# Phase 1 dt path: full-width PE transpose of the biased dt projection, and the waits that hand the shared transpose bank to the x transposes

A Trainium2 kernel in raw Bass, reviewed for correctness before it was run.

## The reference

~~~python
import numpy as np
import jax
import jax.numpy as jnp
def _softmax(x, axis=-1):
    return jax.nn.softmax(x, axis=axis)
def _gelu(x):
    return jax.nn.gelu(x, approximate=True)
def _silu(x):
    return jax.nn.silu(x)
def _sigmoid(x):
    return jax.nn.sigmoid(x)
def _layernorm(x, axis=-1, eps=1e-05):
    m = jnp.mean(x, axis=axis, keepdims=True)
    v = jnp.var(x, axis=axis, keepdims=True)
    return (x - m) / jnp.sqrt(v + eps)
def _scatter_add(tgt, idx, src, axis=0):
    return tgt.at[idx].add(src)
def _segment_sum(src, seg, n):
    return jax.ops.segment_sum(src, seg, n)
kernel_name = 'mk_seq_preln_d1_jaxref_r2_e9754b'
def setup_inputs(seed: int=0):
    np.random.seed(seed)
    _w = jnp.asarray
    def _L0_attn_setup():
        import jax, jax.numpy as jnp
        import numpy as np
        import math
        DIM_MODEL = 512
        DIM_STATE = 128
        DIM_CONV = 4
        EXPAND = 2
        DIM_HEAD = 64
        NGROUPS = 1
        CHUNK = 128
        DIM_INNER = EXPAND * DIM_MODEL
        DIM_SSD = DIM_INNER
        NHEAD = DIM_SSD // DIM_HEAD
        D_IN_PROJ = 2 * DIM_INNER + 2 * NGROUPS * DIM_STATE + NHEAD
        CONV_DIM = DIM_SSD + 2 * NGROUPS * DIM_STATE
        EPS = 1e-05
        def _ssd(x, dt, A, Bm, Cm):
            b, L, h, p = x.shape
            n = Bm.shape[-1]
            c = L // CHUNK
            xc = x.reshape(b, c, CHUNK, h, p)
            dtc = dt.reshape(b, c, CHUNK, h)
            Bc = Bm.reshape(b, c, CHUNK, n)
            Cc = Cm.reshape(b, c, CHUNK, n)
            a = dtc * A
            A_cs = jnp.cumsum(a, axis=2)
            Lmat = jnp.exp(A_cs[:, :, :, None, :] - A_cs[:, :, None, :, :])
            causal = jnp.tril(jnp.ones((CHUNK, CHUNK), bool))
            Lmat = jnp.where(causal[None, None, :, :, None], Lmat, 0.0)
            CB = jnp.einsum('bcin,bcjn->bcij', Cc, Bc)
            scores = CB[..., None] * Lmat * dtc[:, :, None, :, :]
            y = jnp.einsum('bcijh,bcjhp->bcihp', scores, xc)
            decay_end = jnp.exp(A_cs[:, :, -1:, :] - A_cs)
            states = jnp.einsum('bcjh,bcjn,bcjhp->bchpn', dtc * decay_end, Bc, xc)
            chunk_decay = jnp.exp(A_cs[:, :, -1, :])
            def step(carry, inp):
                s, d = inp
                return (carry * d[:, :, None, None] + s, carry)
            init = jnp.zeros((b, h, p, n), x.dtype)
            _, prevs = jax.lax.scan(step, init, (jnp.moveaxis(states, 1, 0), jnp.moveaxis(chunk_decay, 1, 0)))
            prevs = jnp.moveaxis(prevs, 0, 1)
            y = y + jnp.einsum('bcin,bchpn->bcihp', Cc, prevs) * jnp.exp(A_cs)[..., None]
            return y.reshape(b, L, h, p)
        key = jax.random.key(seed)
        ks = jax.random.split(key, 8)
        B, L = (2, 2048)
        u = jax.random.normal(ks[0], (B, L, DIM_MODEL), dtype=jnp.float32)
        in_proj_w = jax.random.normal(ks[1], (D_IN_PROJ, DIM_MODEL), dtype=jnp.float32) / np.sqrt(DIM_MODEL)
        conv_w = jax.random.normal(ks[2], (CONV_DIM, DIM_CONV), dtype=jnp.float32) / np.sqrt(DIM_CONV)
        conv_b = jnp.zeros((CONV_DIM,), jnp.float32)
        dt = jnp.exp(jax.random.uniform(ks[3], (NHEAD,)) * (math.log(0.1) - math.log(0.001)) + math.log(0.001))
        dt_bias = dt + jnp.log(-jnp.expm1(-dt))
        A_log = jnp.log(jax.random.uniform(ks[4], (NHEAD,), minval=1.0, maxval=16.0))
        D = jnp.ones((NHEAD,), jnp.float32)
        norm_w = jnp.ones((DIM_SSD,), jnp.float32)
        out_proj_w = jax.random.normal(ks[5], (DIM_MODEL, DIM_INNER), dtype=jnp.float32) / np.sqrt(DIM_INNER)
        return dict(u=u, in_proj_w=in_proj_w, conv_w=conv_w, conv_b=conv_b, dt_bias=dt_bias, A_log=A_log, D=D, norm_w=norm_w, out_proj_w=out_proj_w)
    _L0_attn_in = _L0_attn_setup()
    def _L0_ffn_setup():
        import jax, jax.numpy as jnp
        import numpy as np
        def _bitlinear(x, w_latent):
            scale = jax.lax.stop_gradient(jnp.clip(jnp.mean(jnp.abs(w_latent), axis=1, keepdims=True), 1e-05, None))
            tern = jnp.clip(jnp.round(w_latent / scale), -1.0, 1.0)
            w = w_latent + jax.lax.stop_gradient(tern - w_latent)
            return x @ (w * scale).T
        key = jax.random.key(seed)
        ks = jax.random.split(key, 6)
        dim, hidden, rank = (512, 2048, 16)
        B, S = (4, 2048)
        x = jax.random.normal(ks[0], (B, S, dim), dtype=jnp.float32)
        w_fc = 0.02 * jax.random.normal(ks[1], (hidden, dim), dtype=jnp.float32)
        w_proj = 0.02 * jax.random.normal(ks[2], (dim, hidden), dtype=jnp.float32)
        u = 0.02 * jax.random.normal(ks[3], (hidden, rank), dtype=jnp.float32)
        v = 0.02 * jax.random.normal(ks[4], (rank, dim), dtype=jnp.float32)
        fast_b = jax.random.normal(ks[5], (rank, rank), dtype=jnp.float32)
        gate = jnp.float32(0.05)
        return {'x': x, 'fast_b': fast_b, 'w_fc': w_fc, 'w_proj': w_proj, 'u': u, 'v': v, 'gate': gate}
    _L0_ffn_in = _L0_ffn_setup()
    _d = {'L0_attn_u': _L0_attn_in['u'], 'L0_attn_in_proj_w': _L0_attn_in['in_proj_w'], 'L0_attn_conv_w': _L0_attn_in['conv_w'], 'L0_attn_conv_b': _L0_attn_in['conv_b'], 'L0_attn_dt_bias': _L0_attn_in['dt_bias'], 'L0_attn_A_log': _L0_attn_in['A_log'], 'L0_attn_D': _L0_attn_in['D'], 'L0_attn_norm_w': _L0_attn_in['norm_w'], 'L0_attn_out_proj_w': _L0_attn_in['out_proj_w'], 'L0_ffn_fast_b': _L0_ffn_in['fast_b'], 'L0_ffn_w_fc': _L0_ffn_in['w_fc'], 'L0_ffn_w_proj': _L0_ffn_in['w_proj'], 'L0_ffn_u': _L0_ffn_in['u'], 'L0_ffn_v': _L0_ffn_in['v'], 'L0_ffn_gate': _L0_ffn_in['gate']}
    _x0 = _d['L0_attn_u']
    _d['L0_attn_u'] = jax.random.normal(jax.random.fold_in(jax.random.key(seed), 1), (2, 4096, 512), dtype=_x0.dtype)
    del _x0
    return _d
def reference(L0_attn_u, L0_attn_in_proj_w, L0_attn_conv_w, L0_attn_conv_b, L0_attn_dt_bias, L0_attn_A_log, L0_attn_D, L0_attn_norm_w, L0_attn_out_proj_w, L0_ffn_fast_b, L0_ffn_w_fc, L0_ffn_w_proj, L0_ffn_u, L0_ffn_v, L0_ffn_gate):
    def _L0_attn_ref(u, in_proj_w, conv_w, conv_b, dt_bias, A_log, D, norm_w, out_proj_w):
        import jax, jax.numpy as jnp
        import numpy as np
        import math
        DIM_MODEL = 512
        DIM_STATE = 128
        DIM_CONV = 4
        EXPAND = 2
        DIM_HEAD = 64
        NGROUPS = 1
        CHUNK = 128
        DIM_INNER = EXPAND * DIM_MODEL
        DIM_SSD = DIM_INNER
        NHEAD = DIM_SSD // DIM_HEAD
        D_IN_PROJ = 2 * DIM_INNER + 2 * NGROUPS * DIM_STATE + NHEAD
        CONV_DIM = DIM_SSD + 2 * NGROUPS * DIM_STATE
        EPS = 1e-05
        def _ssd(x, dt, A, Bm, Cm):
            b, L, h, p = x.shape
            n = Bm.shape[-1]
            c = L // CHUNK
            xc = x.reshape(b, c, CHUNK, h, p)
            dtc = dt.reshape(b, c, CHUNK, h)
            Bc = Bm.reshape(b, c, CHUNK, n)
            Cc = Cm.reshape(b, c, CHUNK, n)
            a = dtc * A
            A_cs = jnp.cumsum(a, axis=2)
            Lmat = jnp.exp(A_cs[:, :, :, None, :] - A_cs[:, :, None, :, :])
            causal = jnp.tril(jnp.ones((CHUNK, CHUNK), bool))
            Lmat = jnp.where(causal[None, None, :, :, None], Lmat, 0.0)
            CB = jnp.einsum('bcin,bcjn->bcij', Cc, Bc)
            scores = CB[..., None] * Lmat * dtc[:, :, None, :, :]
            y = jnp.einsum('bcijh,bcjhp->bcihp', scores, xc)
            decay_end = jnp.exp(A_cs[:, :, -1:, :] - A_cs)
            states = jnp.einsum('bcjh,bcjn,bcjhp->bchpn', dtc * decay_end, Bc, xc)
            chunk_decay = jnp.exp(A_cs[:, :, -1, :])
            def step(carry, inp):
                s, d = inp
                return (carry * d[:, :, None, None] + s, carry)
            init = jnp.zeros((b, h, p, n), x.dtype)
            _, prevs = jax.lax.scan(step, init, (jnp.moveaxis(states, 1, 0), jnp.moveaxis(chunk_decay, 1, 0)))
            prevs = jnp.moveaxis(prevs, 0, 1)
            y = y + jnp.einsum('bcin,bchpn->bcihp', Cc, prevs) * jnp.exp(A_cs)[..., None]
            return y.reshape(b, L, h, p)
        b, L, _ = u.shape
        zxbcdt = u @ in_proj_w.T
        z = zxbcdt[..., :DIM_SSD]
        xBC = zxbcdt[..., DIM_SSD:DIM_SSD + CONV_DIM]
        dt_raw = zxbcdt[..., DIM_SSD + CONV_DIM:]
        xp = jnp.pad(xBC, ((0, 0), (DIM_CONV - 1, 0), (0, 0)))
        xconv = conv_b + sum((conv_w[:, k] * xp[:, k:k + L, :] for k in range(DIM_CONV)))
        xBC = jax.nn.silu(xconv)
        x = xBC[..., :DIM_SSD]
        Bm = xBC[..., DIM_SSD:DIM_SSD + DIM_STATE]
        Cm = xBC[..., DIM_SSD + DIM_STATE:]
        dt = jax.nn.softplus(dt_raw + dt_bias)
        A = -jnp.exp(A_log)
        xh = x.reshape(b, L, NHEAD, DIM_HEAD)
        y = _ssd(xh, dt, A, Bm, Cm) + xh * D[:, None]
        y = y.reshape(b, L, DIM_SSD)
        y = y * jax.nn.silu(z)
        y = y * jax.lax.rsqrt(jnp.mean(y * y, axis=-1, keepdims=True) + EPS) * norm_w
        return y @ out_proj_w.T
    def _L0_ffn_ref(x, fast_b, w_fc, w_proj, u, v, gate):
        import jax, jax.numpy as jnp
        import numpy as np
        def _bitlinear(x, w_latent):
            scale = jax.lax.stop_gradient(jnp.clip(jnp.mean(jnp.abs(w_latent), axis=1, keepdims=True), 1e-05, None))
            tern = jnp.clip(jnp.round(w_latent / scale), -1.0, 1.0)
            w = w_latent + jax.lax.stop_gradient(tern - w_latent)
            return x @ (w * scale).T
        h = _bitlinear(x, w_fc) + gate * (x @ v.T @ fast_b.T @ u.T)
        r = jnp.maximum(h, 0.0)
        return _bitlinear(r * r, w_proj)
    x = L0_attn_u
    x = x + _L0_attn_ref(_layernorm(x, axis=-1), L0_attn_in_proj_w, L0_attn_conv_w, L0_attn_conv_b, L0_attn_dt_bias, L0_attn_A_log, L0_attn_D, L0_attn_norm_w, L0_attn_out_proj_w)
    x = x + _L0_ffn_ref(_layernorm(x, axis=-1), L0_ffn_fast_b, L0_ffn_w_fc, L0_ffn_w_proj, L0_ffn_u, L0_ffn_v, L0_ffn_gate)
    return x
_drawn_inputs = setup_inputs
def setup_inputs(seed=0):
    import zlib
    import numpy as np
    out = dict(_drawn_inputs(seed))
    spreads = {'L0_attn_conv_b': (0.0, 0.1), 'L0_attn_D': (1.0, 0.2), 'L0_attn_norm_w': (1.0, 0.2)}
    factors = {'L0_ffn_fast_b': 8.0, 'L0_ffn_u': 8.0, 'L0_ffn_v': 8.0}
    for name, (base, spread) in spreads.items():
        noise = np.random.default_rng([zlib.crc32(name.encode()), seed]).standard_normal(out[name].shape)
        drawn = base * np.exp(spread * noise) if base else spread * noise
        out[name] = jnp.asarray(drawn.astype(out[name].dtype))
    for name, factor in factors.items():
        out[name] = (out[name] * factor).astype(out[name].dtype)
    return out
~~~

## The kernel before

This version deadlocked:

~~~text
DeadlockException: Deadlock detected!
simulate(): machine quiescent with 13 timeline(s) still parked — deadlock:
  core 0 I-197: parked on SemWait { wait: SyncWait { sync_type: semaphore, id: 156, ant_name: Some("y_ready"), wait_mode: sem_ge_imm, wait_value: Some(63), wait_reg: None }, receive_overhead_ns: 0 }
  core 0 I-2475: parked on SemWait { wait: SyncWait { sync_type: semaphore, id: 119, ant_name: Some("dt_v"), wait_mode: sem_ge_imm, wait_value: Some(33), wait_reg: None }, receive_overhead_ns: 12 }
  core 0 I-304: parked on SemWait { wait: SyncWait { sync_type: semaphore, id: 136, ant_name: Some("x_tok_ready"), wait_mode: sem_ge_imm, wait_value: Some(160), wait_reg: None }, receive_overhead_ns: 8 }
  core 0 I-3527: parked on SemWait { wait: SyncWait { sync_type: semaphore, id: 135, ant_name: Some("xT_ps"), wait_mode: sem_ge_imm, wait_value: Some(156), wait_reg: None }, receive_overhead_ns: 8 }
  core 0 I-3529: parked on DeviceAcquire { device: Engine { engine: Activation, component: WAIT_STAGE }, role: OTHER, parts: DeviceParts { mask: 65535, mode: 0 } }
  core 0 I-3531: parked on DeviceAcquire { device: Engine { engine: Activation, component: WAIT_STAGE }, role: OTHER, parts: DeviceParts { mask: 65535, mode: 0 } }
  core 0 I-3533: parked on DeviceAcquire { device: Engine { engine: Activation, component: WAIT_STAGE }, role: OTHER, parts: DeviceParts { mask: 65535, mode: 0 } }
[cut]
~~~

Parts that the change does not touch are left out, as marked.

~~~python
from contextlib import ExitStack
import concourse.bass as bass
from concourse import mybir
P = 128
F32 = mybir.dt.float32
F32R = mybir.dt.float32r
ALU = mybir.AluOpType
ACT = mybir.ActivationFunctionType
BATCH = 2
SEQ = 4096
DM = 512
KD = DM // P
HEADS = 16
HD = 64
DI = HEADS * HD
NST = 128
TAPS = 4
HIST = TAPS - 1
MX = (DI + 2 * NST) // P
PAIRS = MX // 2
HID = 2048
MF = HID // P
MI = DI // P
RANK = 16
TOK = 256
CH = TOK // P
UNITS = BATCH * SEQ // TOK
ITERS = UNITS // 2
LN_EPS = 1e-5
QUAD = 4
NQ = HEADS // QUAD
W_ZX = 2 * DI + 2 * NST
W_ALL = W_ZX + HEADS
Z0, X0, DT0 = 0, DI, W_ZX
G2 = DI // 512
LR = 80
# ... lines 37 to 39 left out
class Unit:
    def __init__(self, it, b):
        self.it, self.b = it, b
        self.n = it * 2 + b
    def back(self, k):
        return Unit(self.it - k // 2, self.b) if k % 2 == 0 else Unit(
            self.it - (k - self.b + 1) // 2, 1 - self.b)
    def ahead(self, k):
        return Unit(self.it + (self.b + k) // 2, (self.b + k) % 2)
    def exists(self):
        return not isinstance(self.n, int) or 0 <= self.n < UNITS
def wait(eng, signal, unit, k):
    value = unit.n * signal.per_unit + k
    if isinstance(value, int) and value <= 0:
        return
    eng.wait_ge(signal.sem, value)
# ... lines 56 to 63 left out
def mm3(pe, out, parts_l, parts_r, first=True, last=True):
    n = len(parts_l[0])
    combos = [(0, 0), (0, 1), (1, 0)]
    ins = None
    for k in range(n):
        for j, (a, b) in enumerate(combos):
            ins = pe.matmul(out, parts_l[a][k], parts_r[b][k],
                            start=first and k == 0 and j == 0, stop=last and k == n - 1 and j == 2)
    return ins
def inverse_root(pool, out, mean_square, eps_t, power_t, unit, added, ready):
# ... lines 74 to 76 left out
def phase1(nc, x, w_in, conv_w, conv_b, dt_bias, a_log, d_skip, ident_d, tri_d, yg):
    with ExitStack() as ctx:
        def sb(name, shape, dt=F32):
            return ctx.enter_context(nc.sbuf_tensor(name, shape, dt))
        def ps(name):
            return ctx.enter_context(nc.psum_tensor(name, [P, 512], F32))
        def sem(name):
            return ctx.enter_context(nc.semaphore(name))
# ... lines 85 to 96 left out
        x_tok = sb("x_tok", [P, 2, CH, DI])
        zs = sb("zs", [P, 2, CH, DI])
        e_buf = sb("e_buf", [P, 2, QUAD, P])
        xdt = sb("xdt", [P, DI])
        xdd = sb("xdd", [P, DI])
        xd = sb("xd", [P, DI])
        y = sb("y", [P, 2, DI])
        state = sb("state", [P, 2, DI])
        cbm = sb("cbm", [P, 2, P])
        ident = sb("ident", [P, P])
        tri = sb("tri", [P, P])
        ones = sb("ones", [P, P])
        sel = sb("sel", [48, HEADS], F32R)
        acsT = sb("acsT", [48, 2, TOK], F32R)
        st = sb("st", [P, 2, CH, 6])
        mv = sb("mv", [P, 2, CH, 2])
        rstd = sb("rstd", [P, 2, CH])
        eps_t = sb("eps_t", [P, CH])
        pace = sb("pace", [P, 1])
        power_t = sb("power_t", [P, CH])
        v = sb("v", [P, 2, CH, HEADS])
        nabs = sb("nabs", [P, 2, CH, HEADS])
        ex = sb("ex", [P, 2, CH, HEADS])
        ln1p = sb("ln1p", [P, 2, CH, HEADS])
        dt = sb("dt", [P, 2, CH, HEADS])
        a = sb("a", [P, 2, CH, HEADS])
        cum = sb("cum", [P, 2, 3, CH, HEADS])
        ecum = sb("ecum", [P, 2, 3, CH, HEADS])
        neg_a = sb("neg_a", [P, 1, HEADS])
        bias_dt = sb("bias_dt", [HEADS, 1])
        vT = sb("vT", [HEADS, TOK])
        d_b = sb("d_b", [P, HEADS])
        cw = sb("cw", [P, MX, TAPS])
        cb = sb("cb", [P, MX])
        ps_t = ps("ps_t")
        ps_x = [ps(f"ps_x{i}") for i in range(2)]
        ps_b = [ps(f"ps_b{i}") for i in range(2)]
        ps_y = [ps(f"ps_y{i}") for i in range(2)]
        ps_i = ps("ps_i")
        w_load = [sem(f"w_load{i}") for i in range(2)]
        c_load = sem("c_load")
        w_hi_done = sem("w_hi_done")
        w_lo_done = sem("w_lo_done")
        setup = sem("setup")
        setup_act = sem("setup_act")
        def stage(k):
            t = x_tok if k % 2 == 0 else zs
            return t[:, :, :, :].rearrange("p b c d -> p (b c d)")[:, 0:W_ALL]
        with nc.Block() as block:
            @block.sync
            def _(sp):
                for k in range(KD):
                    if k >= 2:
                        sp.wait_ge(w_lo_done, k - 1)
                    sp.dma_start(stage(k), w_in[k * P:(k + 1) * P, :]).then_inc(w_load[k % 2], 16)
                sp.dma_start(ident[:, :], ident_d).then_inc(c_load, 16)
                sp.dma_start(tri[:, :], tri_d).then_inc(c_load, 16)
                sp.dma_start(neg_a[:, 0, :], a_log.partition_broadcast(P)).then_inc(c_load, 16)
                sp.dma_start(bias_dt[:, :], dt_bias.unsqueeze(1)).then_inc(c_load, 16)
                sp.dma_start(d_b[:, :], d_skip.partition_broadcast(P)).then_inc(c_load, 16)
                sp.dma_start(cw[:, :, :], conv_w.rearrange("(m p) k -> p m k", p=P)).then_inc(c_load, 16)
                sp.dma_start(cb[:, :], conv_b.rearrange("(m p) -> p m", p=P),
                             allow_slow_non_contiguous=True).then_inc(c_load, 16)
            @block.scalar
            def _(act):
                for k in range(KD):
                    act.wait_ge(w_load[k % 2], 16 * (k // 2 + 1))
                    act.activation(w_hi[:, k, :], stage(k), ACT.Copy).then_inc(w_hi_done, 1)
                act.wait_ge(c_load, 16 * 7)
                act.activation(neg_a[:, 0, :], neg_a[:, 0, :], ACT.Exp).then_inc(setup_act, 1)
            @block.vector
            def _(dve):
                dve.memset(state[:, :, :], 0.0).then_inc(setup, 1)
                dve.memset(raw[:, :, :, 0:HIST], 0.0).then_inc(setup, 1)
                dve.memset(ones[:, :], 1.0).then_inc(setup, 1)
                dve.memset(acsT[:, :, :].bitcast(F32), 0.0).then_inc(setup, 1)
                dve.memset(sel[:, :].bitcast(F32), 0.0).then_inc(setup, 1)
                dve.memset(eps_t[:, :], LN_EPS).then_inc(setup, 1)
                dve.memset(power_t[:, :], -0.5).then_inc(setup, 1)
                dve.wait_ge(setup, 7)
                for k in range(KD):
                    dve.wait_ge(w_hi_done, k + 1)
                    dve.tensor_tensor(w_lo[:, k, :], stage(k), w_hi[:, k, :].bitcast(F32),
                                      ALU.subtract).then_inc(w_lo_done, 1)
                dve.wait_ge(c_load, 16 * 7)
                dve.tensor_copy(sel[0:HEADS, :], ident[0:HEADS, 0:HEADS]).then_inc(setup, 1)
                dve.tensor_copy(sel[32:32 + HEADS, :], ident[32:32 + HEADS, 32:32 + HEADS]).then_inc(setup, 1)
                dve.wait_ge(setup_act, 1)
                dve.tensor_scalar(neg_a[:, 0, :], neg_a[:, 0, :], -1.0, None, ALU.mult).then_inc(setup, 1)
        x_loaded = [sig(f"x_loaded{b}", 8) for b in range(2)]
        ln_step = sig("ln_step", 4)
        rstd_eps = sig("rstd_eps", 1)
        rstd_ready = sig("rstd_ready", 1)
        xn_ready = sig("xn_ready", 2)
        xnT_ps = sig("xnT_ps", 2)
        hi_ready = sig("hi_ready", 2)
        lo_ready = sig("lo_ready", 2)
        dt_ps = sig("dt_ps", 1)
        dt_vT = sig("dt_vT", 1)
        vT_ps = sig("vT_ps", 1)
        dt_v = sig("dt_v", 1)
        dt_nabs = sig("dt_nabs", 1)
        dt_ex = sig("dt_ex", 1)
        dt_ln = sig("dt_ln", 1)
        dt_ready = sig("dt_ready", 1)
        a_ready = sig("a_ready", 1)
        cum_ps = sig("cum_ps", 1)
        cum_step = sig("cum_step", 4)
        cum_ready = sig("cum_ready", 1)
        ecum_ready = sig("ecum_ready", 1)
# ... lines 207 to 212 left out
        xT_ps = sig("xT_ps", PAIRS)
        x_tok_ready = sig("x_tok_ready", PAIRS)
        z_ps = sig("z_ps", CH * G2)
        zs_ready = sig("zs_ready", CH * G2)
# ... lines 217 to 237 left out
        X_ORDER = [("dt", 0), ("z", 0), ("z", 1), ("z", 2), ("z", 3), ("x", 0), ("x", 1), ("x", 2),
                   ("cum", 0), ("x", 3), ("x", 4)]
        NX = len(X_ORDER)
        X_FREED = {"dt": dt_vT, "x": tap_ready, "cum": cum_ready, "z": zs_ready}
        XT_BANK = [ps_t, ps_b[0], ps_b[1], ps_t, ps_b[0]]
        def x_bank(u, use):
            return ps_x[(u.b * NX + X_ORDER.index(use)) % 2]
        with nc.Block() as block:
            @block.sync
            def _(sp):
                def load(u):
                    if u.exists():
                        wait(sp, xn_ready, u.back(2), CH)
                        sp.dma_start(x_in[:, u.b, :, :], x_v[u.b, u.it]).then_inc(x_loaded[u.b].sem, 16)
                def step(u):
                    load(u.ahead(2))
                    for c in range(CH):
                        wait(sp, y_ready, u, c + 1)
                        sp.dma_start(yg_v[u.b, u.it, c], y[:, c, :]).then_inc(y_stored[c].sem, 16)
                for n in range(2):
                    load(Unit(0, 0).ahead(n))
                over_units(sp, step)
                for c in range(CH):
                    sp.wait_ge(y_stored[c].sem, 16 * UNITS)
            @block.gpsimd
            def _(pool):
                def ln_root(u):
                    if u.exists():
                        wait(pool, ln_step, u, 4)
                        wait(pool, xn_ready, u.back(2), CH)
                        inverse_root(pool, rstd[:, u.b, :], mv[:, u.b, :, 1], eps_t[:, :],
                                     power_t[:, :], u, rstd_eps, rstd_ready)
                def step(u):
                    for c in range(CH):
                        if c == 1:
                            ln_root(u.ahead(2))
                        if c == 0:
                            wait(pool, x_tok_ready, u, PAIRS)
                        wait(pool, y_skip, u, c)
                        pool.tensor_tensor(
# ... lines 278 to 285 left out
            def _(pe):
                def x_free(u, use):
                    j = X_ORDER.index(use) - 2
                    w = u if j >= 0 else u.back(1)
                    kind, i = X_ORDER[j % NX]
                    wait(pe, X_FREED[kind], w, i + 1)
                def transpose_xn(u):
                    if not u.exists():
                        return
                    for c in range(CH):
                        wait(pe, xn_ready, u, c + 1)
                        if c == 0:
                            wait(pe, x_tok_ready, u.back(2), 4)
                        else:
                            wait(pe, lo_ready, u, c)
                        for k in range(KD):
                            ins = pe.transpose(ps_t[:, k * P:(k + 1) * P], xn[:, c, k * P:(k + 1) * P],
                                               ident[:, :])
                        ins.then_inc(xnT_ps.sem, 1)
                def xn_parts(c0, n):
                    return [[t[:, k, c0:c0 + n] for k in range(KD)] for t in (xnT_hi, xnT_lo)]
                def w_parts(c0, n):
                    return [[t[:, k, c0:c0 + n] for k in range(KD)] for t in (w_hi, w_lo)]
                def project_dt(u):
                    x_free(u, ("dt", 0))
                    wait(pe, lo_ready, u, CH)
                    mm3(pe, x_bank(u, ("dt", 0))[0:HEADS, 0:TOK], w_parts(DT0, HEADS),
                        xn_parts(0, TOK)).then_inc(dt_ps.sem, 1)
                def transpose_dt(u):
                    wait(pe, dt_vT, u, 1)
                    for c in range(CH):
                        ins = pe.transpose(ps_t[:, c * HEADS:(c + 1) * HEADS], vT[:, c * P:(c + 1) * P],
                                           ident[0:HEADS, 0:HEADS])
                    ins.then_inc(vT_ps.sem, 1)
                def project_x(u, i):
                    x_free(u, ("x", i))
                    bank = x_bank(u, ("x", i))
                    for m in (2 * i, 2 * i + 1):
                        ins = mm3(pe, bank[:, (m % 2) * TOK:(m % 2 + 1) * TOK],
                                  w_parts(X0 + m * P, P), xn_parts(0, TOK))
                    ins.then_inc(x_ps.sem, 1)
                def cumulate(u):
                    x_free(u, ("cum", 0))
                    wait(pe, a_ready, u, 1)
                    bank = x_bank(u, ("cum", 0))
                    a_u = a[:, u.b, :, :].rearrange("p c h -> p (c h)")
                    pe.matmul(bank[:, 0:CH * HEADS], tri[:, :], a_u, start=True, stop=True)
                    pe.matmul(bank[:, 32:32 + CH * HEADS], ones[:, :], a_u, start=True, stop=True)
                    for c in range(CH):
                        ins = pe.matmul(bank[0:HEADS, (c + 1) * P:(c + 2) * P], a[:, u.b, c, :], tri[:, :],
                                        start=True, stop=True)
                    ins.then_inc(cum_ps.sem, 1)
                def project_z(u, i):
                    x_free(u, ("z", i))
                    c, g = divmod(i, G2)
                    mm3(pe, x_bank(u, ("z", i))[:, :], xn_parts(c * P, P),
                        w_parts(Z0 + g * 512, 512)).then_inc(z_ps.sem, 1)
                def transpose_x(u, i):
                    bank = XT_BANK[i]
                    if i == 0:
                        wait(pe, dt_v, u.ahead(1), 1)
                    elif i < 3:
                        wait(pe, seg_ready, u, i)
                    else:
                        wait(pe, x_tok_ready, u, i - 2)
                    wait(pe, xc_ready, u, i + 1)
                    if i < PAIRS - 1:
                        for c in range(CH):
                            for m in range(2):
                                o = (c * 2 + m) * P
                                ins = pe.transpose(bank[:, o:o + P], acc[:, 2 * i + m, c * P:(c + 1) * P],
                                                   ident[:, :])
                    else:
                        for c in range(CH):
                            ins = pe.transpose(bank[:, c * P:(c + 1) * P], bcT[:, u.b, 0, c * P:(c + 1) * P],
                                               ident[:, :])
                    ins.then_inc(xT_ps.sem, 1)
                def y_bank(c, i):
                    return ps_y[(c * 5 + i) % 2]
                def c_dot_b(u, c):
                    if c == 0:
                        wait(pe, xc_ready, u, PAIRS)
                    wait(pe, st_added, u, G2 * c - 1)
                    s = slice(c * P, (c + 1) * P)
                    pe.matmul(y_bank(c, 0)[:, 0:P], bcT[:, u.b, 0, s], bcT[:, u.b, 1, s],
                              start=True, stop=True).then_inc(cb_ps.sem, 1)
                def broadcast(u, c, q):
                    if not u.exists():
                        return
                    wait(pe, seg_ready, u, c * NQ + q - 1)
                    if c == 0 and q == 0:
                        wait(pe, cum_ready, u, 1)
                    if c == 0 and q == 2:
                        wait(pe, x_tok_ready, u, PAIRS)
                    for h in range(QUAD):
                        ins = pe.matmul(ps_b[q % 2][:, h * P:(h + 1) * P],
# ... lines 382 to 384 left out
                def off_diagonal(u, c, g):
                    wait(pe, st_added, u.back(1 + 1), 2 * G2) if c == 0 else None
                    wait(pe, st_added, u, G2 * c)
                    if g == 1:
# ... lines 389 to 392 left out
                def new_state(u, c, g):
                    wait(pe, y_off, u, G2 * c + g + 1)
                    wait(pe, xdd_ready, u, c + 1)
                    if c == 0 and g == 0:
                        wait(pe, x_tok_ready, u, PAIRS)
                    pe.matmul(y_bank(c, 3 + g)[:, :], b_tok[:, u.b, c, :], xdd[:, g * 512:(g + 1) * 512],
                              start=True, stop=True).then_inc(st_ps.sem, 1)
# ... lines 400 to 428 left out
                def step(u):
                    n = u.ahead(1)
                    more = n.exists()
                    if more:
                        project_dt(n)
# ... lines 434 to 452 left out
                    if more:
                        broadcast(n, 0, 0)
                        broadcast(n, 0, 1)
                        transpose_xn(n.ahead(1))
                u0 = Unit(0, 0)
                transpose_xn(u0)
# ... lines 459 to 468 left out
                broadcast(u0, 0, 1)
                transpose_xn(u0.ahead(1))
                over_units(pe, step)
            @block.scalar
            def _(act):
                def xn_high(u):
                    if not u.exists():
                        return
                    for c in range(CH):
                        wait(act, xnT_ps, u, c + 1)
                        wait(act, x_ps, u.back(1), PAIRS)
                        act.activation(xnT_hi[:, :, c * P:(c + 1) * P],
                                       ps_t[:, :].rearrange("p (k t) -> p k t", k=KD),
                                       ACT.Copy).then_inc(hi_ready.sem, 1)
                def softplus(u):
# ... lines 484 to 490 left out
                def raw_copy(u, i):
                    wait(act, x_ps, u, i + 1)
                    wait(act, hist_done, u.back(2), 1)
                    act.activation(raw[:, u.b, 2 * i:2 * i + 2, HIST:HIST + TOK],
                                   x_bank(u, ("x", i))[:, :].rearrange("p (m t) -> p m t", m=2),
                                   ACT.Copy).then_inc(raw_ready.sem, 1)
                    wait(act, xT_ps, u.back(1), min(i + 1, 4))
                    if i == 4:
                        wait(act, xc_ready, u.back(1), PAIRS)
                    for s in range(2):
                        m = 2 * i + s
                        ins = act.activation(acc[:, m, :], x_bank(u, ("x", i))[:, s * TOK:(s + 1) * TOK],
                                             ACT.Identity, bias=cb[:, m:m + 1],
                                             scale=cw[:, m, TAPS - 1:TAPS])
# ... lines 505 to 510 left out
                def x_tok_copy(u, i):
                    wait(act, xT_ps, u, i + 1)
                    if i < PAIRS - 1:
                        act.activation(x_tok[:, u.b, :, i * 256:(i + 1) * 256],
                                       XT_BANK[i][:, :].rearrange("p (c d) -> p c d", c=CH),
                                       ACT.Copy).then_inc(x_tok_ready.sem, 1)
                    else:
                        act.activation(b_tok[:, u.b, :, :],
                                       XT_BANK[i][:, 0:CH * P].rearrange("p (c d) -> p c d", c=CH),
                                       ACT.Copy).then_inc(x_tok_ready.sem, 1)
                def silu_z(u, i):
                    c, g = divmod(i, G2)
                    wait(act, z_ps, u, i + 1)
                    wait(act, y_ready, u.back(2), CH)
                    act.activation(zs[:, u.b, c, g * 512:(g + 1) * 512], x_bank(u, ("z", i))[:, :],
                                   ACT.Silu).then_inc(zs_ready.sem, 1)
                def decay(u, c, q):
                    if not u.exists():
                        return
                    wait(act, bc_ps, u, c * NQ + q + 1)
# ... lines 531 to 539 left out
                def step(u):
                    n = u.ahead(1)
                    more = n.exists()
                    for i in range(PAIRS):
                        silu_x(u, i)
                        if i:
                            x_tok_copy(u, i - 1)
                        if more and i < CH * G2:
                            silu_z(n, i)
                    x_tok_copy(u, 4)
# ... lines 550 to 564 left out
                    if more:
# ... lines 566 to 568 left out
                        decay(n, 0, 1)
                        xn_high(n.ahead(1))
                u0 = Unit(0, 0)
                xn_high(u0)
# ... lines 573 to 580 left out
                decay(u0, 0, 1)
                xn_high(u0.ahead(1))
                over_units(act, step)
            @block.vector
            def _(dve):
# ... lines 586 to 589 left out
                def statistics(u):
                    if not u.exists():
                        return
                    b = u.b
                    dve.wait_ge(x_loaded[b].sem, (u.it + 1) * 16)
                    for c in range(CH):
                        dve.bn_stats(st[:, b, c, :], x_in[:, b, c, :]).then_inc(ln_step.sem, 1)
                    wait(dve, ln_step, u, CH)
                    dve.memset(pace[:, :], 0.0)
                    for c in range(CH):
                        dve.bn_aggr(mv[:, b, c, :], st[:, b, c, :]).then_inc(ln_step.sem, 1)
                def normalise(u):
                    if not u.exists():
                        return
                    b = u.b
                    wait(dve, rstd_ready, u, 1)
                    wait(dve, xnT_ps, u.back(1), CH)
                    for c in range(CH):
                        dve.tensor_scalar(xn[:, c, :], x_in[:, b, c, :], mv[:, b, c, 0:1],
                                          rstd[:, b, c:c + 1], ALU.subtract, ALU.mult
                                          ).then_inc(xn_ready.sem, 1)
                def xn_low(u):
                    if not u.exists():
                        return
                    for c in range(CH):
                        wait(dve, hi_ready, u, c + 1)
                        dve.tensor_tensor(xnT_lo[:, :, c * P:(c + 1) * P],
                                          ps_t[:, :].rearrange("p (k t) -> p k t", k=KD),
                                          xnT_hi[:, :, c * P:(c + 1) * P].bitcast(F32), ALU.subtract
                                          ).then_inc(lo_ready.sem, 1)
                def dt_bias(u):
                    wait(dve, dt_ps, u, 1)
                    dve.tensor_scalar(vT[:, :], x_bank(u, ("dt", 0))[0:HEADS, 0:TOK], bias_dt[:, 0:1], None,
                                      ALU.add).then_inc(dt_vT.sem, 1)
                def dt_first(u):
                    b = u.b
                    wait(dve, vT_ps, u, 1)
                    dve.tensor_copy(v[:, b], ps_t[:, 0:CH * HEADS].rearrange("p (c h) -> p c h", c=CH)
                                    ).then_inc(dt_v.sem, 1)
                    wait(dve, dt_v, u, 1)
                    dve.scalar_tensor_tensor(nabs[:, b], v[:, b], -1.0, v[:, b], ALU.mult, ALU.min
                                             ).then_inc(dt_nabs.sem, 1)
                def dt_second(u):
                    b = u.b
                    wait(dve, dt_ln, u, 1)
                    dve.scalar_tensor_tensor(dt[:, b], v[:, b], 0.0, ln1p[:, b], ALU.max, ALU.add
                                             ).then_inc(dt_ready.sem, 1)
                    wait(dve, dt_ready, u, 1)
                    dve.tensor_tensor(a[:, b], dt[:, b], neg_a[:, :, :].to_broadcast([P, CH, HEADS]),
                                      ALU.mult).then_inc(a_ready.sem, 1)
                def cum_copy(u):
                    b = u.b
                    bank = x_bank(u, ("cum", 0))
                    acs = bank[:, 0:CH * HEADS].rearrange("p (c h) -> p c h", c=CH)
                    tot = bank[:, 32:32 + CH * HEADS].rearrange("p (c h) -> p c h", c=CH)
                    accT = bank[0:HEADS, P:P + TOK]
                    wait(dve, cum_ps, u, 1)
                    dve.tensor_copy(cum[:, b, 0], acs).then_inc(cum_step.sem, 1)
                    dve.tensor_copy(acsT[0:HEADS, b, :], accT).then_inc(cum_step.sem, 1)
                    dve.tensor_copy(cum[:, b, 2], tot).then_inc(cum_step.sem, 1)
                    wait(dve, cum_step, u, 1)
                    dve.tensor_tensor(cum[:, b, 1], tot, cum[:, b, 0], ALU.subtract
                                      ).then_inc(cum_step.sem, 1)
                    wait(dve, cum_step, u, 2)
                    dve.tensor_tensor(acsT[32:32 + HEADS, b, :], accT, acsT[0:HEADS, b, :].bitcast(F32),
                                      ALU.subtract).then_inc(cum_ready.sem, 1)
                def convolve(u, i):
                    b = u.b
# ... lines 658 to 673 left out
                def prepare(u, c):
# ... lines 675 to 680 left out
                    if c == 0:
                        wait(dve, x_tok_ready, u, PAIRS)
                        wait(dve, ecum_ready, u, 1)
                    dve.tensor_tensor(heads(xdt[:, :]), heads(x_tok[:, b, c, :]), per_head(dt[:, b, c, :]),
                                      ALU.mult).then_inc(xdt_ready.sem, 1)
                    wait(dve, xdt_ready, u, c + 1)
# ... lines 687 to 747 left out
                def step(u):
                    n = u.ahead(1)
                    more = n.exists()
                    if more:
                        dt_bias(n)
# ... lines 753 to 757 left out
                    def fill0(k):
                        if not more:
                            return
                        if k == 0:
                            statistics(n.ahead(1))
                        elif k == 1:
                            convolve(n, 0)
                        else:
                            dt_second(n)
                    def fill1(k):
                        if not more:
                            return
                        if k == 0:
                            convolve(n, 1)
                        elif k == 1:
                            normalise(n.ahead(1))
                            cum_copy(n)
                        else:
# ... lines 776 to 778 left out
                    if more:
                        xn_low(n.ahead(1))
                u0 = Unit(0, 0)
                statistics(u0)
# ... lines 783 to 786 left out
                dt_second(u0)
                statistics(u0.ahead(1))
                for i in range(3):
                    convolve(u0, i)
                cum_copy(u0)
                normalise(u0.ahead(1))
                xn_low(u0.ahead(1))
                over_units(dve, step)
def phase2(nc, x, yg, norm_w, w_out, w_fc, w_proj, u_t, v_lr, fast_bt, gate, ident_d, out):
    with ExitStack() as ctx:
        def sb(name, shape, dt=F32):
            return ctx.enter_context(nc.sbuf_tensor(name, shape, dt))
        def sem(name):
            return ctx.enter_context(nc.semaphore(name))
# ... lines 801 to 822 left out
        sfc = sb("sfc", [P, MF])
        ident = sb("ident2", [P, P])
        ones = sb("ones2", [P, P])
        nw = sb("nw", [P, MI])
# ... lines 827 to 839 left out
        banks = [ctx.enter_context(nc.psum_tensor(f"q{i}", [P, 512], F32)) for i in range(8)]
# ... lines 841 to 870 left out
        LR_STEPS = 10
        with nc.Block() as block:
            @block.sync
            def _(sp):
                sp.dma_start(ident[:, :], ident_d).then_inc(const_in, 16)
                sp.dma_start(gate_b[:, :], gate.partition_broadcast(P)).then_inc(const_in, 16)
                sp.dma_start(vr[:, :], v_lr).then_inc(const_in, 16)
# ... lines 878 to 940 left out
            def _(dve):
# ... lines 942 to 967 left out
                for j in range(4):
                    dve.wait_ge(col_ps, j + 1)
                    dve.tensor_scalar(sfc[:, 4 * j:4 * j + 4],
                                      banks[4 + j][:, :].rearrange("p (i t) -> p i t", i=4)[:, :, 0],
                                      2.0, None, ALU.mult).then_inc(col_read, 1)
                dve.wait_ge(lr_in, 16 * 2)
                dve.wait_ge(const_in, 16 * 5)
                dve.wait_ge(zeroed, 3)
                for h in range(2):
# ... lines 977 to 982 left out
                    dve.wait_ge(lr_step, n + 2)
                    dve.tensor_scalar(u_half[h], u_half[h], 0.5, None, ALU.mult).then_inc(lr_step, 1)
                    dve.wait_ge(lr_step, n + 3)
                    dve.tensor_copy(lr_u[0:RANK, cols], u_half[h])
# ... lines 987 to 997 left out
                dve.wait_ge(tern_done, 8)
                dve.tensor_scalar(so[:, :], so[:, :], 2.0, None, ALU.mult).then_inc(half_done, 1)
                dve.wait_ge(wo_in, 16)
                for m in range(MI):
# ... lines 1002 to 1039 left out
        with nc.Block() as block:
            @block.sync
            def _(sp):
                def load(u):
                    if not u.exists():
                        return
                    wait(sp, yT_ps, u.back(2), 4)
                    wait(sp, rms_step, u.back(2), 4)
                    sp.dma_start(y_in[:, u.b], y_v[u.it, u.b]).then_inc(y_loaded[u.b].sem, 16)
                    wait(sp, out_ready, u.back(2), CH)
                    sp.dma_start(x1[:, u.b], x_v[u.it, u.b]).then_inc(xr_loaded[u.b].sem, 16)
                def step(u):
# ... lines 1052 to 1061 left out
            def _(pool):
                def roots(u):
                    if not u.exists():
                        return
                    wait(pool, rms_step, u, 8)
                    wait(pool, x1_ready, u.back(2), CH)
                    inverse_root(pool, rms[:, u.b, :], msq[:, u.b, :], eps_t[:, :], power_t[:, :],
                                 u, rms_eps, rms_ready)
                    wait(pool, ln_step, u, 4)
                    wait(pool, xn_ready, u.back(2), CH)
                    inverse_root(pool, rstd[:, u.b, :], mv[:, u.b, :, 1], eps_t[:, :], power_t[:, :],
                                 u, rstd_eps, rstd_ready)
# ... lines 1074 to 1076 left out
            def _(pe):
                def parts(hi, lo, n, c0, w):
                    return [[t[:, k, c0:c0 + w] for k in range(n)] for t in (hi, lo)]
                def transpose_y(u, i):
                    if i == 0:
                        pe.wait_ge(y_loaded[u.b].sem, (u.it + 1) * 16)
                    if i < 2:
                        wait(pe, xT_lo_ready, u.back(1), i + 1)
                    else:
                        wait(pe, yT_lo_ready, u, i - 1)
# ... lines 1087 to 1093 left out
                def project_out(u, c):
                    if c == 0:
                        wait(pe, yT_lo_ready, u, 4)
                        wait(pe, zl_ready, u.back(1), 1)
                    else:
                        wait(pe, x1_ready, u.back(1), c + 1)
                    mm3(pe, ps_o[c][:, :], parts(yT_hi, yT_lo, MI, c * P, P),
                        parts(wo_hi, wo_lo, MI, 0, DM)).then_inc(o_ps.sem, 1)
# ... lines 1102 to 1126 left out
                def down(u, c):
                    wait(pe, scaled, u.back(1), c + 1)
                    for f in range(MF):
                        if c == 0 and f % 2 == 0:
# ... lines 1131 to 1161 left out
            def _(act):
                def y_high(u, i):
                    wait(act, yT_ps, u, i + 1)
                    wait(act, o_ps, u.back(1), CH)
                    act.activation(flat(yT_hi[:, 2 * i:2 * i + 2, :]), ps_t[i % 2][:, :], ACT.Copy
                                   ).then_inc(yT_hi_ready.sem, 1)
                def x_high(u, c):
                    wait(act, xT_ps, u, c + 1)
                    wait(act, up_ps, u.back(1), MF // 2)
                    act.activation(xnT_hi[:, :, c * P:(c + 1) * P],
                                   ps_t[c][:, :].rearrange("p (k t) -> p k t", k=KD),
# ... lines 1173 to 1200 left out
            def _(dve):
# ... lines 1202 to 1232 left out
                def normalise(u):
# ... lines 1234 to 1241 left out
                    wait(dve, rstd_ready, u, 1)
                    wait(dve, xT_ps, u.back(1), CH)
                    for c in range(CH):
                        dve.tensor_scalar(xn[:, c, :], x1[:, b, c, :], mv[:, b, c, 0:1],
# ... lines 1246 to 1261 left out
                def split_squares(u, i):
                    wait(dve, sq_ready, u, i + 1)
                    if i == 0:
                        wait(dve, down_ps, u.back(1), CH)
                    dve.tensor_copy(r_hi[:, 2 * i:2 * i + 2, :], r[:, i % 2]).then_inc(r_hi_ready.sem, 1)
                    wait(dve, r_hi_ready, u, i + 1)
# ... lines 1268 to 1307 left out
def kernel(**inputs):
# ... lines 1309 to 1336 left out
    for name, value in data.items():
        value = np.ascontiguousarray(value)
        data[name] = value
        d[name] = nc.dram_tensor(f"{name}_dram", list(value.shape), mybir.dt.from_np(value.dtype),
                                 kind="ExternalInput").ap()
    yg = nc.dram_tensor("gated_dram", [BATCH, SEQ, DI], F32, kind="Internal").ap()
    out = nc.dram_tensor("out_dram", [BATCH, SEQ, DM], F32, kind="ExternalOutput").ap()
# ... lines 1344 to 1350 left out
~~~

## The change

The dt projection is produced as heads by tokens, biased into `vT`, and turned to tokens by heads on the PE through `ps_t`. This version pads `vT` to 128 zeroed partitions, so the turn is an ordinary 128×128 transpose with the full identity. The reader then picks the first 16 columns of each chunk. The first x transpose of a unit takes `ps_t` after the next unit's dt has been read; the last unit, which has no successor, waits instead for the previous unit's last copy out of that bank.

~~~diff
--- before.py
+++ after.py
@@ -123,9 +123,9 @@
         cum = sb("cum", [P, 2, 3, CH, HEADS])
         ecum = sb("ecum", [P, 2, 3, CH, HEADS])
         neg_a = sb("neg_a", [P, 1, HEADS])
         bias_dt = sb("bias_dt", [HEADS, 1])
-        vT = sb("vT", [HEADS, TOK])
+        vT = sb("vT", [P, TOK])
         d_b = sb("d_b", [P, HEADS])
         cw = sb("cw", [P, MX, TAPS])
         cb = sb("cb", [P, MX])
         ps_t = ps("ps_t")
@@ -172,9 +172,10 @@
                 dve.memset(acsT[:, :, :].bitcast(F32), 0.0).then_inc(setup, 1)
                 dve.memset(sel[:, :].bitcast(F32), 0.0).then_inc(setup, 1)
                 dve.memset(eps_t[:, :], LN_EPS).then_inc(setup, 1)
                 dve.memset(power_t[:, :], -0.5).then_inc(setup, 1)
-                dve.wait_ge(setup, 7)
+                dve.memset(vT[:, :], 0.0).then_inc(setup, 1)
+                dve.wait_ge(setup, 8)
                 for k in range(KD):
                     dve.wait_ge(w_hi_done, k + 1)
                     dve.tensor_tensor(w_lo[:, k, :], stage(k), w_hi[:, k, :].bitcast(F32),
                                       ALU.subtract).then_inc(w_lo_done, 1)
@@ -313,10 +314,9 @@
                         xn_parts(0, TOK)).then_inc(dt_ps.sem, 1)
                 def transpose_dt(u):
                     wait(pe, dt_vT, u, 1)
                     for c in range(CH):
-                        ins = pe.transpose(ps_t[:, c * HEADS:(c + 1) * HEADS], vT[:, c * P:(c + 1) * P],
-                                           ident[0:HEADS, 0:HEADS])
+                        ins = pe.transpose(ps_t[:, c * P:(c + 1) * P], vT[:, c * P:(c + 1) * P], ident[:, :])
                     ins.then_inc(vT_ps.sem, 1)
                 def project_x(u, i):
                     x_free(u, ("x", i))
                     bank = x_bank(u, ("x", i))
@@ -341,10 +341,12 @@
                     mm3(pe, x_bank(u, ("z", i))[:, :], xn_parts(c * P, P),
                         w_parts(Z0 + g * 512, 512)).then_inc(z_ps.sem, 1)
                 def transpose_x(u, i):
                     bank = XT_BANK[i]
-                    if i == 0:
+                    if i == 0 and u.ahead(1).exists():
                         wait(pe, dt_v, u.ahead(1), 1)
+                    elif i == 0:
+                        wait(pe, x_tok_ready, u.back(1), 4)
                     elif i < 3:
                         wait(pe, seg_ready, u, i)
                     else:
                         wait(pe, x_tok_ready, u, i - 2)
@@ -618,14 +620,14 @@
                                           xnT_hi[:, :, c * P:(c + 1) * P].bitcast(F32), ALU.subtract
                                           ).then_inc(lo_ready.sem, 1)
                 def dt_bias(u):
                     wait(dve, dt_ps, u, 1)
-                    dve.tensor_scalar(vT[:, :], x_bank(u, ("dt", 0))[0:HEADS, 0:TOK], bias_dt[:, 0:1], None,
+                    dve.tensor_scalar(vT[0:HEADS, :], x_bank(u, ("dt", 0))[0:HEADS, 0:TOK], bias_dt[:, 0:1], None,
                                       ALU.add).then_inc(dt_vT.sem, 1)
                 def dt_first(u):
                     b = u.b
                     wait(dve, vT_ps, u, 1)
-                    dve.tensor_copy(v[:, b], ps_t[:, 0:CH * HEADS].rearrange("p (c h) -> p c h", c=CH)
+                    dve.tensor_copy(v[:, b], ps_t[:, 0:CH * P].rearrange("p (c h) -> p c h", c=CH)[:, :, 0:HEADS]
                                     ).then_inc(dt_v.sem, 1)
                     wait(dve, dt_v, u, 1)
                     dve.scalar_tensor_tensor(nabs[:, b], v[:, b], -1.0, v[:, b], ALU.mult, ALU.min
                                              ).then_inc(dt_nabs.sem, 1)
~~~

## The check

The check is the build for the chip, then a run in the instruction-level simulator with its race detector on. The run must end, and the outputs must be finite and agree with the reference within bounds. The ways it can end:

A. it passes
B. a data race: two accesses to the same memory (SBUF, PSUM or DRAM) that nothing orders, a PSUM bank conflict among them
C. a semaphore race: a wait that different increments can meet, or an increment or clear that is not ordered with a wait and can change what the wait sees
D. deadlock or hang: instructions wait on each other for ever, whether the build finds the cycle, the simulator stops, or the run times out
E. NaN or inf turns up in an output or on the way
F. wrong values: finite, but they differ from the reference by more than the check allows
G. a read of memory that was never written or still holds another tile's data, or an access out of bounds
H. the build refuses the kernel: no space, an operand or instruction that the hardware rules do not allow, or a check of the builder such as low-precision accumulation
I. the chip stops the program with an error

## The review, before the run

**The old stop.** UNITS is 32. For unit 31, `wait(pe, dt_v, u.ahead(1), 1)` asked for 32·1+1 = 33, while `dt_v` ends at 32. The other parked values follow from that: `xT_ps` 31·5+1 = 156, `x_tok_ready` 31·5+5 = 160, `y_ready` 31·2+1 = 63. They are immediates, so the tail has integer units and `u.ahead(1).exists()` is false there. In a symbolic loop body it returns true, which keeps the old wait.

**New tail wait.** `u.back(1)` of Unit(15,1) is Unit(15,0), n = 30, so the wait is `x_tok_ready` ≥ 154. ACT reaches it with `x_tok_copy(30, 3)`, which does not depend on unit 31's x transposes. No cycle.

**Is it enough for ps_t?** Uses before `transpose_x(31, 0)`:
- `transpose_xn(31)` is read by `xn_high` and `xn_low`. `project_dt(31)` waits `lo_ready` for CH, and `xn_low` itself waits `hi_ready`.
- `transpose_dt(31)` is read by `dt_first(31)`. `transpose_x(30, 0)` waited for `dt_v` of 31.
- `transpose_x(30, 0)` and `(30, 3)` are read by ACT copies. The count of 154 covers both.
- `transpose_xn(32)` returns early.

The bank is free of readers, so there is no collision of the kind the Trainium skill's PSUM page describes.

**Remaining tail.** Transposes 1 and 2 need `seg_ready` 1 and 2 of unit 31, from broadcasts and decays queued at the end of step 30. Transposes 3 and 4 need `x_tok_ready` 1 and 2, from copies 0 and 1. ACT interleaves `silu_x(u, i)` and `x_tok_copy(u, i - 1)`, so these advance. Visible work on a successor is guarded by `more` or `exists()`.

**Wider transpose.** `transpose_dt` now writes columns 0–255 instead of 0–31. The other visible users of `ps_t` take the whole bank, so this adds no new conflicting pair. The earlier orderings still apply: `lo_ready` before it, `dt_v` after it, and `x_tok_ready` count 4 before the next `transpose_xn`. In the prologue that last wait is skipped for unit 1, but `xn_ready` comes from DVE after unit 0's dt work.

**vT contents.** `dve.memset(vT[:, :], 0.0)` fills all 128 partitions. `dt_bias` rewrites only `vT[0:HEADS, :]`, so rows 16–127 stay finite zero and no unwritten row feeds the PE. The setup block's end orders the memset before PE, as it does for `ones`. `dt_bias(n)` cannot overwrite `vT` in flight, because `dt_first` of the previous unit waited for `vT_ps` on the same engine.

**Setup count.** Eight memsets precede `dve.wait_ge(setup, 8)`, and all eight increment `setup`. The three later increments have no waiter in the block, which is shown whole.

**Shapes and space.** The transpose has the form of `transpose_xn`: 128×128 fp32 with `ident[:, :]`. The read is `[P, 2, 128]` cut to `[:, :, 0:HEADS]`, which matches `v[:, b]`. Heads land in columns 0–15 and 128–143, all written. `vT` still takes 1 KiB per partition.

**x bank rotation.** NX is 11, odd, so `(u.b * NX + index) % 2` alternates across units. `("dt", 0)` waits for `("x", 3)` of the previous unit, which used that bank.

**Numerics.** Zero rows add nothing to the selected columns. The softplus pieces shown, −|v| then max(v, 0) plus the log term, are sound.

**Least trust.** The hidden remainder of unit 31 and phase 2 deserve the least trust, because the previous run stopped before either finished. The phase 2 waits that can be seen look backward or are guarded, and the yg handoff is closed by `sp.wait_ge(y_stored[c].sem, 16 * UNITS)`. Accuracy of the hidden decay and ternary code cannot be closed from the text shown.

Chances: A 79%, B 5%, C 1%, D 5%, E 2%, F 5%, G 1%, H 1%, I 1%.

Forecast: A.

## The result

The version passed the check.

## Why

The printed deadlock and this pass together decide the main point. `UNITS` is 2·4096/256 = 32, so units run 0 to 31. In the old code `wait(pe, dt_v, u.ahead(1), 1)` asked for 32·1+1 = 33 on unit 31. `dt_v` counts one per unit and ends at 32. In code order the waiter is `transpose_x(31, 0)` in PE's last step. The increment it wanted belongs to `dt_first` of a unit 32 that does not exist, so the stop came from a missing increment and not from a cycle.

The other printed waits follow from it. `xT_ps` 156 = 31·5+1, `x_tok_ready` 160 = 31·5+5 and `y_ready` 63 = 31·2+1 wait for that first transpose itself or for work behind it.

**The replacement wait.** `wait(pe, x_tok_ready, u.back(1), 4)` gives 30·5+4 = 154 for unit 31. The fourth copy of unit 30 meets it, and that copy needs none of unit 31's x transposes. It does stand behind `silu_z` and the dt read of unit 31, which are queued ahead of them. The value also fits the bank: `XT_BANK` puts transposes 0 and 3 in `ps_t`, and the count of 154 covers the copies of both. In earlier units `transpose_xn` takes the bank in between, and its own `wait(pe, x_tok_ready, u.back(2), 4)` for unit 32 would be the same 154. That call returns early in the tail, so the new branch restores the wait it skipped.

The same count taken from unit 31, 159, would have hung again: copy 3 of that unit comes after the transpose that waits (not run). Leaving the wait out may have done no harm. `new_state` waits for `x_tok_ready` with `PAIRS`, which is 155 for unit 30. If its call lies in step 30, PE has already passed 154. The call sites are left out, so this stays open.

**The wider transpose.** `dve.memset(vT[:, :], 0.0)` writes all 128 rows in the setup block, and `dt_bias` rewrites only `vT[0:HEADS, :]`. Rows 16 to 127 therefore stay zero. Without the memset the transpose would read unwritten SBUF, which the simulator fills with NaN (not run).

The reader's stride moved along with the writer's. Chunk c now starts at column c·128, and `dt_first` reads `0:CH * P` split by chunk, then `[:, :, 0:HEADS]`. With the old read `0:CH * HEADS`, chunk 1 would have taken columns 16 to 31. Those hold the transposed zero rows, so the result would be finite and wrong (not run).

**Order on ps_t around dt.** The write now covers columns 0 to 255. `project_dt` waits for `lo_ready` of the whole unit, so the split readers have finished. `transpose_x` of the unit before waits for `dt_v`, so the dt reader has finished. `dt_first` waits for `vT_ps` before DVE can reach the next `dt_bias`, so `vT` is not overwritten during a transpose.

**Setup count.** Eight memsets increment `setup` ahead of `dve.wait_ge(setup, 8)`.

**Not settled.** Two things changed at once, and no run separates them. The printed stop is explained by the `dt_v` wait alone. That earlier run reached unit 31 with the 16-row transpose, but its outputs are not shown to have been compared, so nothing tells whether the padding was needed.

## On a chip

The pass does not show a chip run: the Trainium skill's PSUM page says that two engines on one bank and quadrant at once raise an error and spoil data, and here the order on `ps_t` rests on semaphores, as the code shows. Accuracy is also open. The race detector covers the first in the simulator; nothing shown tests either on a chip.

## The review in hindsight

The forecast was right. The deciding step was to count the last unit: "For unit 31, `wait(pe, dt_v, u.ahead(1), 1)` asked for 32·1+1 = 33, while `dt_v` ends at 32", then to match the other parked values to the same unit. That turned the old stop into one missing increment. The review next argued that 154 is reached without unit 31's x transposes, and it listed the users of `ps_t` to see that no reader was left.

It also checked the widened write and the narrowed read as a pair, together with the memset that covers the padding rows.

One thing was not followed up. `new_state` makes PE wait for `x_tok_ready` with `PAIRS`, which is 155 for unit 30 and stronger than the new 154. Asking whether PE passes it first would have shown that the new wait may be redundant. This did not affect the forecast.

## What to carry to other kernels

In a pipelined loop, put the last trip's number into every wait that looks ahead and compare it with the total the producer ever increments; a target above that total is never met, and the waiting engine and all that depends on it stop. When such a wait is replaced for the last trip, list the remaining users of the buffer on every engine, check that each is covered by some wait, and check that the new count is reached without any work queued behind that wait. When a transpose is padded, check three places together: the padding is written, the writer's column stride, and the reader's stride and slice.
